# A change to a kernel

A Trainium2 kernel in raw Bass for eight cores. Each change is traced through the code before it is run; then its result is given, and at the end why.

## The inputs

From the reference program:

~~~python
kernel_name = 'mk_adj_ffn_d2_adj_r2_f52f26'
~~~

The reference program's inputs, by name, type and shape, before any split over the cores:

~~~text
x: float32 [64, 128, 128]
adj: float32 [64, 128, 128]
L0_gnn_eps: float32 [1]
L0_gnn_W1: float32 [128, 256]
L0_gnn_b1: float32 [256]
L0_gnn_W2: float32 [256, 128]
L0_gnn_b2: float32 [128]
L0_ffn_Wg: float32 [128, 8]
L0_ffn_bg: float32 [8]
L0_ffn_W1: float32 [8, 128, 256]
L0_ffn_b1: float32 [8, 256]
L0_ffn_W2: float32 [8, 256, 128]
L0_ffn_b2: float32 [8, 128]
L1_gnn_W1: float32 [5, 128, 256]
L1_gnn_b1: float32 [5, 256]
L1_gnn_W2: float32 [5, 256, 128]
L1_gnn_b2: float32 [5, 128]
L1_gnn_fusion_w: float32 [5]
L1_ffn_router_w: float32 [8, 128]
L1_ffn_w1: float32 [8, 128, 128]
L1_ffn_b1: float32 [8, 128]
L1_ffn_w2: float32 [8, 128, 128]
L1_ffn_b2: float32 [8, 128]
~~~

## The kernel

This version passes the check below. Parts that the changes do not touch are left out, as marked.

~~~python
from contextlib import ExitStack
import concourse.bass as bass
from concourse import mybir
F32 = mybir.dt.float32
F32R = mybir.dt.float32r
BF16 = mybir.dt.bfloat16
ALU = mybir.AluOpType
ACT = mybir.ActivationFunctionType
AX = mybir.AxisListType.X
P = 128
CORES = 8
B = 64 // CORES
SIZES = (2, 4, 2)
GROUPS = len(SIZES)
FROM = [sum(SIZES[:n]) for n in range(GROUPS)]
T = max(SIZES) * P
E = 8
HALVES = 2
C0 = E * HALVES
C1 = E
QUARTERS = 4
QUARTER = C0 * P // QUARTERS
STAGED = 2 * QUARTERS
Z_RING = 3
RING = 6
ROWS1 = 32
SOON = 2
LAG = 4
WARM = 20
PARTS = 3
ONES = PARTS * E
NODES = [list(range(25)), [0, 1, 2, 3, 4, 5, 6, 7, 8], [0, 9, 10, 11, 12, 13, 14], [6, 7, 8, 12, 13, 14],
         [3, 4, 5, 9, 10, 11]]
FIRST = [sum(len(n) for n in NODES[:k]) for k in range(len(NODES))]
USED = sum(len(n) for n in NODES)
S = 64
PAIRS = B // 2
EPS = 1e-5
PHASES = [(0, n) for n in range(GROUPS)] + [(1, n) for n in range(GROUPS)]
CHUNKS = [(p, layer, n, t) for p, (layer, n) in enumerate(PHASES) for t in range(C1 if layer else C0)]
ENDS = [sum(C1 if layer else C0 for layer, _ in PHASES[:p + 1]) for p in range(len(PHASES))]
L1_FROM = GROUPS * C0
PIECE = QUARTERS * QUARTER
PIECES = [(n, e, PIECE // (SIZES[n] * P)) for n in range(GROUPS) for e in range(0, E, PIECE // (SIZES[n] * P))]
TINY = {"ident": (P,), "eps": (1,)}
SMALL = {"g0_w1": (2 * P,), "g0_w2": (2, P), "g0_b1": (2,), "g0_b2": (P,),
         "gate_w": (2, E), "gate_b": (E,), "rank": (E,), "shut_rows": (E,), "e0_b1": (C0,)}
MIDDLE = {"e_b2": (2, P), "part_rows": (PARTS,), "fuse_w": (5,), "slot_group": (5,), "slot_token": (2, P)}
LATE = {"g1_w1": (5, 2, P), "g1_w2": (5, 2, P), "g1_b1": (2, S), "g1_b2": (P,), "e1_b1": (C1,)}
PLACES = [
    ("stats1", 1, 2), ("split", 5, 5), ("norm1", 1, 6), ("split", 7, 7), ("xt0", 1, 7), ("split", 6, 7),
    ("block", 0, 12), ("fuse_w", 0, 15), ("split", 3, 15), ("gate", 1, 16), ("gate_order", 1, 17),
    ("block_scale", 0, 18), ("stats0", 2, 22), ("block_turn", 0, 22), ("block_tok", 0, 23), ("norm0", 2, 24),
    ("b2", 0, 27), ("rows0", 1, 29), ("agg0", 2, 32), ("hid0", 2, 33), ("fuse_w_end", 0, 37), ("x1", 2, 37),
    ("y0_copy", 0, 39), ("stats1", 2, 39), ("norm1", 2, 39), ("split", 8, 41), ("xt0", 2, 43), ("back0", 0, 43),
    ("stats2", 0, 43), ("split", 9, 44), ("norm2", 0, 45), ("split", 10, 47), ("agg1", 0, 47), ("gate", 2, 47),
    ("hid1", 0, 49), ("gate_order", 2, 50), ("supp_t", 0, 51), ("supp", 0, 53), ("split", 11, 53), ("rows0", 2, 53),
    ("conv", 0, 54), ("fuse", 0, 56), ("stats3", 0, 56), ("norm3", 0, 57), ("xt1", 0, 60), ("route", 0, 63),
    ("route_order", 0, 68), ("y0_copy", 1, 69), ("tokens", 0, 70), ("route_end", 0, 70), ("back0", 1, 72),
    ("stats2", 1, 73), ("rows1", 0, 73), ("norm2", 1, 75), ("agg1", 1, 82), ("hid1", 1, 84), ("supp_t", 1, 88),
    ("supp", 1, 90), ("conv", 1, 92), ("fuse", 1, 92), ("stats3", 1, 94), ("norm3", 1, 99), ("xt1", 1, 103),
    ("back0", 2, 103), ("y0_copy", 2, 103), ("stats2", 2, 104), ("route", 1, 105), ("route_order", 1, 107),
    ("route_end", 1, 108), ("norm2", 2, 108), ("rows1", 1, 111), ("agg1", 2, 111), ("hid1", 2, 112),
    ("tokens", 1, 113), ("supp_t", 2, 114), ("supp", 2, 115), ("conv", 2, 116), ("fuse", 2, 117), ("stats3", 2, 117),
    ("norm3", 2, 119), ("xt1", 2, 120), ("tokens", 2, 120), ("route", 2, 121), ("route_order", 2, 122),
    ("y1_copy", 0, 122), ("route_end", 2, 124), ("rows1", 2, 126), ("y1_copy", 1, 131), ("back1", 0, 140),
    ("y1_copy", 2, 146), ("back1", 1, 148), ("back1", 2, 151),
]
BESIDE = {}
for step, group, place in PLACES:
    BESIDE.setdefault(place, []).append((step, group))
SPLITS = [0, 1, QUARTERS, 2] + [i for c in sorted(BESIDE) for step, i in BESIDE[c] if step == "split"]
def size(shape):
    n = 1
    for d in shape:
        n = n * d
    return n
def graphs(n):
    return range(FROM[n], FROM[n] + SIZES[n])
def gs(n):
    return slice(FROM[n], FROM[n] + SIZES[n])
def pairs(n):
    return slice(FROM[n] // 2, (FROM[n] + SIZES[n]) // 2)
def tok(n):
    return slice(FROM[n] * P, (FROM[n] + SIZES[n]) * P)
def width(n):
    return SIZES[n] * P
def program(nc, a, kept, out):
    ctx = ExitStack()
    with ctx:
        def sb(name, shape, dt=F32):
            return ctx.enter_context(nc.sbuf_tensor(name, shape, dt))
        def psum(name):
            return ctx.enter_context(nc.psum_tensor(name, [P, T], F32))
        def sem(name):
            return ctx.enter_context(nc.semaphore(name))
# ... lines 97 to 119 left out
        warm = sb("warm", [P, T], BF16)
        eps_col = sb("eps_col", [P, 1])
        pow_half = sb("pow_half", [P, max(PAIRS, *SIZES)])
        table_warm = sb("table_warm", [P, 1])
        pow_base = sb("pow_base", [P, max(5, *SIZES)])
        gate_part = sb("gate_part", [P, 2, 2, E], F32R)
        stage = sb("stage", [P, STAGED, QUARTER])
        w_hi = sb("w_hi", [P, 3, C0 * P], F32R)
        w_lo = sb("w_lo", [P, 3, C0 * P], F32R)
        b2_rest = sb("b2_rest", [P, P])
        b2_rest2 = sb("b2_rest2", [P, P])
        b2_part = sb("b2_part", [P, PARTS, P], BF16)
        b2_mix = sb("b2_mix", [P, PARTS, P])
        e0_b2 = sb("e0_b2", [P, P], BF16)
        shut = sb("shut", [P, E, P], BF16)
        fuse = sb("fuse", [P, 2, P])
        fw = [sb(f"fw{n}", [P, 5]) for n in range(4)]
        fw_col = [sb(f"fw_col{n}", [P, 1]) for n in range(4)]
        x_in = sb("x_in", [P, B, P])
# ... lines 139 to 164 left out
        chosen = sb("chosen", [P, B, E])
        first = sb("first", [P, B, E])
        second = sb("second", [P, B, E])
        picked = sb("picked", [P, B, E])
        total = sb("total", [P, B])
        per_total = sb("per_total", [P, B])
        rows = [sb("rows0", [P, B, P], BF16), sb("rows1", [P, B, ROWS1])]
        rows_t = [sb("rows_t0", [P, B * P], BF16), sb("rows_t1", [ROWS1, B * P])]
        hid = sb("hid", [P, RING, T])
        h_hi = sb("h_hi", [P, RING, T], F32R)
        h_lo = sb("h_lo", [P, RING, T], F32R)
        block = sb("block", [P, PAIRS, P])
        degree = sb("degree", [P, PAIRS])
        no_degree = sb("no_degree", [P, PAIRS])
        safe_degree = sb("safe_degree", [P, PAIRS])
        raised = sb("raised", [P, PAIRS])
        has_degree = sb("has_degree", [P, PAIRS])
        dinv = sb("dinv", [P, PAIRS])
        block_row = sb("block_row", [P, PAIRS, P])
        norm_t = sb("norm_t", [P, PAIRS, P])
        norm_tok = sb("norm_tok", [P, 2, PAIRS, S])
        agg1 = sb("agg1", [P, B, S])
        hid1 = sb("hid1", [P, 2, B, S])
        supp_t = sb("supp_t", [P, B, S])
        supp = sb("supp", [P, PAIRS, P])
# ... lines 190 to 195 left out
        def bank0(n):
            return (pa, pb, pa)[n]
        def bank1(n):
            return (pb, pa, pb)[n]
        names = """tiny_loaded small_loaded middle_loaded late_loaded block_loaded table_loaded
            warm_set pool_consts consts_set bf16_consts gate_w_hi gate_w_lo eps_done w_hi_done w_lo_done
            b2_step e0_b2_done fuse_step fuse_d fuse_pow fuse_done
            adj_done x_b2_done agg0_ps agg0_done hid0_ps hid0_done x1_ps x1_done
            xt_ps0 xt_ps1 xt_hi0 xt_hi1 xt_lo0 xt_lo1 score_ps0 score_ps1 score_done0 score_done1 score_b_done
            pick_step0 pick_step1 order_step0 order_step1 chosen_done soft_d soft_e soft_step
            rows_done0 rows_done1 rows_ps0 rows_ps1 rows_t0 rows_t1
            z_ready gelu_done hi_done0 hi_done1 lo_done0 lo_done1 y_done weighted_done
            y_copied back0_ps back1_ps x2_done out_done
            block_eye deg_step deg_pow dinv_done block_row_done norm_ps norm_t_done tok_ps norm_tok_done
            agg1_ps agg1_done hid1_ps hid1_b_done hid1_done supp_t_ps supp_t_done supp_ps supp_done
            conv_ps conv_b_done conv_done fuse_ps x3_done x3_tokens_done""".split()
        s = {n: sem(n) for n in names}
        ln = [{k: sem(f"ln{n}_{k}") for k in ("stats", "moments", "var", "rstd", "normed")} for n in range(4)]
        def weight(m):
            n, _, experts = PIECES[m]
            place = stage[:, m % 2 * QUARTERS:(m % 2 + 1) * QUARTERS, :]
            return place.rearrange("p q c -> p (q c)").rearrange("p (e t) -> p e t", e=experts)
        def last_of(m):
            n, e, experts = PIECES[m]
            return n * C1 + e + experts
        x_loaded = [sem(f"x_loaded{n}") for n in range(GROUPS)]
        adj_loaded = [sem(f"adj_loaded{n}") for n in range(GROUPS)]
        w_loaded = [sem(f"w_loaded{n}") for n in range(3 * QUARTERS)]
        rows_stored = [sem(f"rows_stored{n}") for n in range(GROUPS)]
        weight_loaded = [[sem(f"weight_loaded{m}_{k}") for k in range(2)] for m in range(len(PIECES))]
        stored = [sem(f"stored{n}") for n in range(GROUPS)]
        def after(eng, name, value):
            if value > 0:
                eng.wait_ge(s[name], value)
        def wide(ap, dim, n):
            return ap.unsqueeze(dim).to_broadcast([*ap.shape[:dim], n, *ap.shape[dim:]])
        def flat(ap):
            return ap.rearrange("p b d -> p (b d)")
        def chain(eng, name, base):
            done = [base]
            def link(ins, wait=True):
                done[0] = done[0] + 1
                ins.then_inc(s[name], 1)
                if wait:
                    eng.wait_ge(s[name], done[0])
            return link
        block_ctx = ctx.enter_context(nc.Block())
        def run_beside(steps, place):
            for step, n in BESIDE.get(place, ()):
                if step in steps:
                    steps[step](n)
        @block_ctx.sync
        def _(sp):
            def load_group(n):
                sp.dma_start(x_in[:, gs(n), :], a["x"][:, gs(n), :]).then_inc(x_loaded[n], 16)
                sp.dma_start(adj[:, gs(n), :], a["adj"][:, gs(n), :]).then_inc(adj_loaded[n], 16)
            def load_quarter(i):
                name, k, q = ("e0_w1", "e0_w2", "e1_w")[i // QUARTERS], i // QUARTERS, i % QUARTERS
                at = slice(q * QUARTER, (q + 1) * QUARTER)
                sp.dma_start(stage[:, i % STAGED, :], a[name][:, at]).then_inc(w_loaded[i], 16)
            load_group(0)
            for i in range(2):
                load_quarter(i)
            load_group(1)
            for i in range(2, QUARTERS):
                load_quarter(i)
            sp.dma_start(middle[:, :], a["middle"]).then_inc(s["middle_loaded"], 16)
            sp.dma_start(block[:, :, :], a["block"]).then_inc(s["block_loaded"], 16)
            for i in range(QUARTERS, 2 * QUARTERS):
                load_quarter(i)
            sp.dma_start(late_in[:, :], a["late"]).then_inc(s["late_loaded"], 16)
            load_group(2)
            for i in range(STAGED, 3 * QUARTERS):
                sp.wait_ge(s["w_lo_done"], SPLITS.index(i - STAGED) + 1)
                load_quarter(i)
            sp.wait_ge(s["w_lo_done"], 3 * QUARTERS)
            for m, (n, e, experts) in enumerate(PIECES):
                if e == 0:
                    sp.wait_ge(s["rows_t1"], n + 1)
                    sp.dma_start(kept[:, tok(n)], rows_t[1][0:E, tok(n)]).then_inc(rows_stored[n], 16)
                    sp.wait_ge(rows_stored[n], 16)
                if m >= 2:
                    sp.wait_ge(s["weighted_done"], last_of(m - 2))
                for k, (at, end) in enumerate(((0, SOON), (SOON, experts))):
                    sp.dma_start(weight(m)[:, at:end, :],
                                 kept[e + at:e + end, tok(n)].unsqueeze(0).to_broadcast([P, end - at, width(n)]))\
                        .then_inc(weight_loaded[m][k], 16)
            for n in range(GROUPS):
                sp.wait_ge(s["out_done"], n + 1)
                sp.dma_start(out[:, gs(n), :], x_out[:, gs(n), :]).then_inc(stored[n], 16)
            for n in range(GROUPS):
                sp.wait_ge(stored[n], 16)
        @block_ctx.scalar
        def _(act):
            def copy(dst, src):
                return nc.scalar.activation(dst, src, ACT.Copy)
            def gelu(c):
                p, layer, n, t = CHUNKS[c]
                act.wait_ge(s["z_ready"], c + 1)
                after(act, f"lo_done{c % 2}", (c - RING) // 2 + 1)
                bias = (e1_b1 if layer else e0_b1)[:, t:t + 1]
                nc.scalar.activation(hid[:, c % RING, 0:width(n)], z[c % Z_RING][:, 0:width(n)], ACT.Gelu, bias=bias)\
                    .then_inc(s["gelu_done"], 1)
            def hi(c):
                n = CHUNKS[c][2]
                if c < L1_FROM:
                    act.wait_ge(s["gelu_done"], c + 1)
                else:
                    act.wait_ge(s["weighted_done"], c - L1_FROM + 1)
                after(act, "y_done", c - RING + 1)
                copy(h_hi[:, c % RING, 0:width(n)], hid[:, c % RING, 0:width(n)]).then_inc(s["hi_done1"], 1)
            def agg0(n):
                act.wait_ge(s["agg0_ps"], n + 1)
                after(act, "hid0_ps", n * HALVES)
                copy(agg0_t[:, 0:width(n)], bank0(n)[:, 0:width(n)]).then_inc(s["agg0_done"], 1)
            def hid0(n):
                after(act, "x1_ps", n)
                for c in range(HALVES):
                    act.wait_ge(s["hid0_ps"], n * HALVES + c + 1)
                    nc.scalar.activation(hid0_t[:, c, 0:width(n)], (pc if c else bank0(n))[:, 0:width(n)], ACT.Relu,
                                         bias=g0_b1[:, c:c + 1])\
                        .then_inc(s["hid0_done"], 1)
            def xt(k, n):
                act.wait_ge(s[f"xt_ps{k}"], n + 1)
                copy(xt_hi[k][:, tok(n)], (bank1 if k else bank0)(n)[:, 0:width(n)]).then_inc(s[f"xt_hi{k}"], 1)
            def rows_copy(k, n):
                act.wait_ge(s[f"rows_ps{k}"], n + 1)
                src = bank1(n)[0:ROWS1, 0:width(n)] if k else bank0(n)[:, :].bitcast(BF16)[:, 0:width(n)]
                copy(rows_t[k][:, tok(n)], src)\
                    .then_inc(s[f"rows_t{k}"], 1)
            def y_copy(p):
                n = PHASES[p][1]
                act.wait_ge(s["y_done"], ENDS[p])
                if p >= 2:
                    layer, m = PHASES[p - 2]
                    act.wait_ge(s[f"back{layer}_ps"], m + 1)
                copy(y_t[:, p % 2, 0:width(n)], acc[p % 2][:, 0:width(n)]).then_inc(s["y_copied"], 1)
            def block_tok(_):
                act.wait_ge(s["tok_ps"], 1)
                copy(norm_tok[:, :, :, :].rearrange("p a b c -> p (a b c)"), pa[:, 0:B * S])\
                    .then_inc(s["norm_tok_done"], 1)
            def slots(bank, n):
                return bank[:, 0:SIZES[n] * S].rearrange("p (b n) -> p b n", b=SIZES[n])[:, :, 0:USED]
            def agg1_copy(n):
                act.wait_ge(s["agg1_ps"], n + 1)
                copy(agg1[:, gs(n), 0:USED], slots(bank1(n), n)).then_inc(s["agg1_done"], 1)
            def hid1_relu(n):
                act.wait_ge(s["hid1_b_done"], n + 1)
                nc.scalar.activation(hid1[:, :, gs(n), 0:USED], hid1[:, :, gs(n), 0:USED], ACT.Relu)\
                    .then_inc(s["hid1_done"], 1)
            def supp_t_copy(n):
                act.wait_ge(s["supp_t_ps"], n + 1)
                copy(supp_t[:, gs(n), 0:USED], slots(bank1(n), n)).then_inc(s["supp_t_done"], 1)
            def supp_copy(n):
                act.wait_ge(s["supp_ps"], n + 1)
                copy(flat(supp[:, pairs(n), :]), bank1(n)[:, 0:SIZES[n] // 2 * P]).then_inc(s["supp_done"], 1)
            def conv_relu(n):
                act.wait_ge(s["conv_b_done"], n + 1)
                nc.scalar.activation(conv[:, pairs(n), :], conv[:, pairs(n), :], ACT.Relu)\
                    .then_inc(s["conv_done"], 1)
            def split(i):
                k, at = i // QUARTERS, slice(i % QUARTERS * QUARTER, (i % QUARTERS + 1) * QUARTER)
                act.wait_ge(w_loaded[i], 16)
                copy(w_hi[:, k, at], stage[:, i % STAGED, :]).then_inc(s["w_hi_done"], 1)
            steps = {"agg0": agg0, "hid0": hid0, "xt0": lambda n: xt(0, n), "xt1": lambda n: xt(1, n),
                     "rows0": lambda n: rows_copy(0, n), "rows1": lambda n: rows_copy(1, n),
                     "y0_copy": y_copy, "y1_copy": lambda n: y_copy(GROUPS + n), "block_tok": block_tok,
                     "agg1": agg1_copy, "hid1": hid1_relu, "supp_t": supp_t_copy, "supp": supp_copy,
                     "conv": conv_relu, "split": split}
            act.dma_start(tiny[:, :], a["tiny"]).then_inc(s["tiny_loaded"], 16)
            act.dma_start(small[:, :], a["small"]).then_inc(s["small_loaded"], 16)
            act.wait_ge(s["pool_consts"], 1)
            nc.scalar.activation(table_warm[:, :], pow_half[:, 0:1], ACT.Gelu).then_inc(s["table_loaded"], 1)
            act.wait_ge(s["tiny_loaded"], 16)
            copy(identb[:, :], ident[:, :]).then_inc(s["bf16_consts"], 1)
            act.wait_ge(s["small_loaded"], 16)
            copy(gate_part[:, :, 0, :], gate_w[:, :, :]).then_inc(s["gate_w_hi"], 1)
            agg0(0)
            split(0)
            split(1)
            hid0(0)
            copy(shut[:, :, :], wide(shut_rows[:, :], 2, P)).then_inc(s["bf16_consts"], 1)
            agg0(1)
            split(QUARTERS)
            xt(0, 0)
            hid0(1)
            split(2)
            rows_copy(0, 0)
            for c in range(len(CHUNKS) + LAG):
                if c < len(CHUNKS):
                    gelu(c)
                run_beside(steps, 2 * c)
                if c % 2 == 0 and 0 < c <= len(CHUNKS):
                    hi(c - 1)
                run_beside(steps, 2 * c + 1)
        @block_ctx.gpsimd
        def _(pool):
            def hi(c):
                n = CHUNKS[c][2]
                if c < L1_FROM:
                    pool.wait_ge(s["gelu_done"], c + 1)
                else:
                    pool.wait_ge(s["weighted_done"], c - L1_FROM + 1)
                after(pool, "y_done", c - RING + 1)
                nc.gpsimd.tensor_scalar(h_hi[:, c % RING, 0:width(n)], hid[:, c % RING, 0:width(n)], 1.0, 0.0,
                                        ALU.mult, ALU.add).then_inc(s["hi_done0"], 1)
            def lo(c):
                w = width(CHUNKS[c][2])
                pool.wait_ge(s["hi_done1"], c // 2 + 1)
                nc.gpsimd.tensor_tensor(h_lo[:, c % RING, 0:w], hid[:, c % RING, 0:w],
                                        h_hi[:, c % RING, 0:w].bitcast(F32), ALU.subtract).then_inc(s["lo_done1"], 1)
            def rstd_pow(k, n):
                pool.wait_ge(ln[k]["var"], n + 1)
                nc.gpsimd.tensor_tensor(rstd[k][:, gs(n)], var_eps[k][:, gs(n)], pow_half[:, 0:SIZES[n]], ALU.pow)\
                    .then_inc(ln[k]["rstd"], 1)
            def x_b2_add(n):
                pool.wait_ge(ln[0]["normed"], n + 1)
                nc.gpsimd.tensor_tensor(x_in[:, gs(n), :], x_in[:, gs(n), :], wide(g0_b2[:, :], 1, SIZES[n]), ALU.add)\
                    .then_inc(s["x_b2_done"], 1)
            def x3_tokens_add(n):
                pool.wait_ge(ln[3]["normed"], n + 1)
                nc.gpsimd.tensor_tensor(x3_tokens[:, gs(n), :], x3[:, gs(n), :], normed[3][:, gs(n), :], ALU.add)\
                    .then_inc(s["x3_tokens_done"], 1)
            def fuse_pow(_):
                pool.wait_ge(s["fuse_d"], 1)
                nc.gpsimd.tensor_tensor(fw[2][:, :], pow_base[:, 0:5], fw[1][:, :], ALU.pow).then_inc(s["fuse_pow"], 1)
            def degree_pow(_):
                pool.wait_ge(s["deg_step"], 3)
                nc.gpsimd.tensor_tensor(raised[:, :], safe_degree[:, :], pow_half[:, 0:PAIRS], ALU.pow)\
                    .then_inc(s["deg_pow"], 1)
            def route_pow(n):
                pool.wait_ge(s["soft_d"], n + 1)
                nc.gpsimd.tensor_tensor(power[:, gs(n)], pow_base[:, 0:SIZES[n]], exponent[:, gs(n)], ALU.pow)\
                    .then_inc(s["soft_e"], 1)
            steps = {"stats0": lambda n: rstd_pow(0, n), "norm0": x_b2_add, "stats1": lambda n: rstd_pow(1, n),
                     "stats2": lambda n: rstd_pow(2, n), "stats3": lambda n: rstd_pow(3, n), "fuse_w": fuse_pow,
                     "block": degree_pow, "route": route_pow, "tokens": x3_tokens_add}
            nc.gpsimd.memset(pow_half[:, :], -0.5).then_inc(s["pool_consts"], 1)
            nc.gpsimd.memset(pow_base[:, :], 2.718281828459045).then_inc(s["pool_consts"], 1)
            pool.wait_ge(s["pool_consts"], 2)
            for k in range(2):
                nc.gpsimd.memset(rows[k][:, :, :], 0.0).then_inc(s["consts_set"], 1)
            rstd_pow(0, 0)
            pool.wait_ge(s["consts_set"], 2)
            nc.gpsimd.memset(rows[0][:, :, ONES:ONES + E], 1.0).then_inc(s["consts_set"], 1)
            pool.wait_ge(s["small_loaded"], 16)
            x_b2_add(0)
            rstd_pow(0, 1)
            nc.gpsimd.memset(supp_t[:, :, :], 0.0).then_inc(s["consts_set"], 1)
            rstd_pow(1, 0)
            x_b2_add(1)
            for c in range(len(CHUNKS) + LAG):
                if c % 2 == 0 and c < L1_FROM:
                    hi(c)
                run_beside(steps, 2 * c)
                if c % 2 == 0 and 0 < c <= len(CHUNKS):
                    lo(c - 1)
                if c % 2 == 1 and c > L1_FROM and c <= len(CHUNKS):
                    hi(c - 1)
                run_beside(steps, 2 * c + 1)
        @block_ctx.vector
        def _(dve):
            V = nc.vector
            def lo(c):
                w = width(CHUNKS[c][2])
                dve.wait_ge(s["hi_done0"], c // 2 + 1)
                V.tensor_tensor(h_lo[:, c % RING, 0:w], hid[:, c % RING, 0:w], h_hi[:, c % RING, 0:w].bitcast(F32),
                                ALU.subtract).then_inc(s["lo_done0"], 1)
            def weigh(c):
                p, layer, n, t = CHUNKS[c]
                w = width(n)
                dve.wait_ge(s["gelu_done"], c + 1)
                m = [k for k, piece in enumerate(PIECES) if piece[0] == n and piece[1] <= t][-1]
                t = t - PIECES[m][1]
                if t in (0, SOON):
                    dve.wait_ge(weight_loaded[m][1 if t else 0], 16)
                V.tensor_tensor(hid[:, c % RING, 0:w], hid[:, c % RING, 0:w], weight(m)[:, t, :], ALU.mult)\
                    .then_inc(s["weighted_done"], 1)
            def norm_stats(k, n, src):
                if k:
# ... lines 476 to 484 left out
            def norm_apply(k, n, src):
                dve.wait_ge(ln[k]["rstd"], n + 1)
                for b in graphs(n):
                    last = V.tensor_scalar(normed[k][:, b, :], src[:, b, :], mean_var[k][:, b, 0:1], rstd[k][:, b:b + 1],
                                           ALU.subtract, ALU.mult)
                last.then_inc(ln[k]["normed"], 1)
            def stats0(n):
                dve.wait_ge(x_loaded[n], 16)
                norm_stats(0, n, x_in)
            def adj_eye(n):
                dve.wait_ge(adj_loaded[n], 16)
                V.scalar_tensor_tensor(out=adj[:, gs(n), :], in0=wide(ident[:, :], 1, SIZES[n]), scalar=eps_col[:, 0:1],
                                       in1=adj[:, gs(n), :], op0=ALU.mult, op1=ALU.add).then_inc(s["adj_done"], 1)
            def norm0(n):
                adj_eye(n)
                norm_apply(0, n, x_in)
            def x1_add(n):
                dve.wait_ge(s["x1_ps"], n + 1)
                dve.wait_ge(s["x_b2_done"], n + 1)
                V.tensor_tensor(flat(x1[:, gs(n), :]), bank0(n)[:, 0:width(n)], flat(x_in[:, gs(n), :]), ALU.add)\
                    .then_inc(s["x1_done"], 1)
            def xt_rest(k, n):
                dve.wait_ge(s[f"xt_hi{k}"], n + 1)
                V.tensor_tensor(xt_lo[k][:, tok(n)], (bank1 if k else bank0)(n)[:, 0:width(n)],
                                xt_hi[k][:, tok(n)].bitcast(F32), ALU.subtract).then_inc(s[f"xt_lo{k}"], 1)
            def rank_scores(k, n):
                g, at = SIZES[n], gs(n)
# ... lines 512 to 514 left out
                if k:
                    V.tensor_tensor(exponent[:, at], sorted_scores[1][:, at, 1], sorted_scores[1][:, at, 0],
                                    ALU.subtract).then_inc(s["soft_d"], 1)
                second_best = sorted_scores[k][:, at, 1:2].to_broadcast([P, g, E])
                link(V.tensor_tensor(reaches[k][:, at, :], score[k][:, at, :], second_best, ALU.is_ge), wait=False)
# ... lines 520 to 523 left out
            def order_scores(k, n):
                link = chain(dve, f"order_step{k}", FROM[n])
                for b in graphs(n):
                    link(V.max(sorted_order[k][:, b, :], order[k][:, b, :]), wait=(b == graphs(n)[-1]))
            def gate(n):
                g, at = SIZES[n], gs(n)
                dve.wait_ge(s["score_ps0"], n + 1)
                parts = bank0(n)[:, 0:2 * g * E].rearrange("p (b a e) -> p b a e", b=g, a=2)
                V.tensor_tensor(score_b[:, at, :], parts[:, :, 0, :], wide(gate_b[:, :], 1, g), ALU.add)\
                    .then_inc(s["score_b_done"], 1)
                dve.wait_ge(s["score_b_done"], n + 1)
                V.tensor_tensor(score[0][:, at, :], parts[:, :, 1, :], score_b[:, at, :], ALU.add)\
                    .then_inc(s["score_done0"], 1)
                dve.wait_ge(s["score_done0"], n + 1)
                rank_scores(0, n)
            def gate_order(n):
                g, at = SIZES[n], gs(n)
                order_scores(0, n)
                V.tensor_tensor(rows[0][:, at, 0:ONES].rearrange("p b (k e) -> p b k e", k=PARTS),
                                wide(order[0][:, at, :], 2, PARTS),
                                sorted_order[0][:, at, 1:2].unsqueeze(2).to_broadcast([P, g, PARTS, E]), ALU.is_ge)\
                    .then_inc(s["rows_done0"], 1)
            def route(n):
                g, at = SIZES[n], gs(n)
                dve.wait_ge(s["score_ps1"], n + 1)
                parts = bank1(n)[:, 0:2 * g * E].rearrange("p (b a e) -> p b e a", b=g, a=2)
                V.tensor_reduce(score[1][:, at, :], parts, AX, ALU.add).then_inc(s["score_done1"], 1)
                dve.wait_ge(s["score_done1"], n + 1)
                rank_scores(1, n)
            def route_order(n):
                g, at = SIZES[n], gs(n)
                order_scores(1, n)
                for place, dst in ((1, chosen), (0, first)):
                    V.tensor_tensor(dst[:, at, :], order[1][:, at, :],
                                    sorted_order[1][:, at, place:place + 1].to_broadcast([P, g, E]), ALU.is_ge)\
                        .then_inc(s["chosen_done"], 1)
# ... lines 560 to 572 left out
            def x2_add(n):
                dve.wait_ge(s["back0_ps"], n + 1)
                V.tensor_tensor(flat(x2[:, gs(n), :]), bank1(n)[:, 0:width(n)], flat(x1[:, gs(n), :]), ALU.add)\
                    .then_inc(s["x2_done"], 1)
            def x3_add(n):
                dve.wait_ge(s["fuse_ps"], n + 1)
                V.tensor_tensor(flat(x3[:, gs(n), :]), bank1(n)[:, 0:width(n)], flat(x2[:, gs(n), :]), ALU.add)\
                    .then_inc(s["x3_done"], 1)
            def out_add(n):
                dve.wait_ge(s["back1_ps"], n + 1)
                dve.wait_ge(s["x3_tokens_done"], n + 1)
                V.tensor_tensor(flat(x_out[:, gs(n), :]), pa[:, 0:width(n)], flat(x3_tokens[:, gs(n), :]), ALU.add)\
                    .then_inc(s["out_done"], 1)
            def block_prepare(_):
                dve.wait_ge(s["block_loaded"], 16)
                V.tensor_tensor(block[:, :, :], block[:, :, :], wide(ident[:, :], 1, PAIRS), ALU.add)\
                    .then_inc(s["block_eye"], 1)
                dve.wait_ge(s["block_eye"], 1)
                link = chain(dve, "deg_step", 0)
                link(V.tensor_reduce(degree[:, :], block[:, :, :], AX, ALU.add))
                link(V.tensor_scalar(no_degree[:, :], degree[:, :], 0.0, None, ALU.is_equal))
                V.tensor_tensor(safe_degree[:, :], degree[:, :], no_degree[:, :], ALU.add).then_inc(s["deg_step"], 1)
# ... lines 595 to 603 left out
            def block_turn(_):
                dve.wait_ge(s["norm_ps"], 1)
                V.tensor_tensor(norm_t[:, :, :], pa[:, 0:PAIRS * P].rearrange("p (a n) -> p a n", a=PAIRS),
                                wide(dinv[:, :], 2, P), ALU.mult).then_inc(s["norm_t_done"], 1)
            def hid1_bias(n):
                g = SIZES[n]
                dve.wait_ge(s["hid1_ps"], n + 1)
                for c in range(2):
                    last = V.tensor_tensor(hid1[:, c, gs(n), 0:USED],
                                           bank1(n)[:, c * g * S:(c + 1) * g * S].rearrange("p (b n) -> p b n", b=g)
                                           [:, :, 0:USED], wide(g1_b1[:, c, 0:USED], 1, g), ALU.add)
                last.then_inc(s["hid1_b_done"], 1)
            def conv_bias(n):
                q = SIZES[n] // 2
                dve.wait_ge(s["conv_ps"], n + 1)
                dve.wait_ge(s["block_row_done"], 1)
                V.tensor_tensor(conv[:, pairs(n), :], bank1(n)[:, 0:q * P].rearrange("p (a d) -> p a d", a=q),
                                wide(g1_b2[:, :], 1, q), ALU.add).then_inc(s["conv_b_done"], 1)
            def split(i):
                k, at = i // QUARTERS, slice(i % QUARTERS * QUARTER, (i % QUARTERS + 1) * QUARTER)
                dve.wait_ge(s["w_hi_done"], SPLITS.index(i) + 1)
                V.tensor_tensor(w_lo[:, k, at], stage[:, i % STAGED, :], w_hi[:, k, at].bitcast(F32), ALU.subtract)\
                    .then_inc(s["w_lo_done"], 1)
            def split_b2(_):
                dve.wait_ge(s["middle_loaded"], 16)
# ... lines 629 to 637 left out
                V.scalar_tensor_tensor(out=e0_b2[:, :], in0=b2_part[:, 2, :], scalar=part_rows[:, 2:3],
                                       in1=b2_mix[:, 1, :], op0=ALU.mult, op1=ALU.add).then_inc(s["e0_b2_done"], 1)
            def fuse_start(_):
                dve.wait_ge(s["middle_loaded"], 16)
                link = chain(dve, "fuse_step", 0)
                link(V.tensor_reduce(fw_col[0][:, :], fuse_w[:, :], AX, ALU.max))
                V.tensor_scalar(fw[1][:, :], fuse_w[:, :], fw_col[0][:, 0:1], None, ALU.subtract)\
                    .then_inc(s["fuse_d"], 1)
# ... lines 646 to 667 left out
            dve.wait_ge(s["tiny_loaded"], 16)
            V.tensor_scalar(eps_col[:, :], eps_in[:, :], 1.0, None, ALU.add).then_inc(s["eps_done"], 1)
            dve.wait_ge(s["eps_done"], 1)
            norm0(0)
            dve.wait_ge(s["gate_w_hi"], 1)
            V.tensor_tensor(gate_part[:, :, 1, :], gate_w[:, :, :], gate_part[:, :, 0, :].bitcast(F32), ALU.subtract)\
                .then_inc(s["gate_w_lo"], 1)
            stats0(1)
            split(0)
            norm0(1)
            x1_add(0)
            norm_stats(1, 0, x1)
            split(1)
            norm_apply(1, 0, x1)
            xt_rest(0, 0)
            split(QUARTERS)
            gate(0)
            dve.wait_ge(s["consts_set"], 3)
            gate_order(0)
            split(2)
            x1_add(1)
            for c in range(len(CHUNKS) + LAG):
                if L1_FROM < c <= len(CHUNKS):
                    weigh(c - 1)
                run_beside(steps, 2 * c)
                if c % 2 == 1 and c < L1_FROM:
                    lo(c - 1)
                if c % 2 == 0 and L1_FROM + 2 <= c <= len(CHUNKS) + 1:
                    lo(c - 2)
                run_beside(steps, 2 * c + 1)
        @block_ctx.tensor
        def _(pe):
            mm = nc.tensor.matmul
            def three(dst, w_hi_, w_lo_, x_hi_, x_lo_, first_=True, last_=True):
                mm(dst, w_hi_, x_hi_, start=first_, stop=False)
                mm(dst, w_hi_, x_lo_, start=False, stop=False)
                return mm(dst, w_lo_, x_hi_, start=False, stop=last_)
            def expert_w(part, third, at):
                return part[:, third, at * P:(at + 1) * P]
            split_seen = [0]
            def weights(third, chunk):
                done = SPLITS.index(third * QUARTERS + chunk * P // QUARTER) + 1
                if done > split_seen[0]:
                    pe.wait_ge(s["w_lo_done"], done)
                    split_seen[0] = done
            def z_mm(c):
                p, layer, n, t = CHUNKS[c]
                dst = z[c % Z_RING][:, 0:width(n)]
                if t == 0:
                    pe.wait_ge(s[f"xt_lo{layer}"], n + 1)
                weights(2 if layer else 0, t)
                after(pe, "gelu_done", c - Z_RING + 1)
                k = 2 if layer else 0
                last = three(dst, expert_w(w_hi, k, t), expert_w(w_lo, k, t), xt_hi[layer][:, tok(n)],
                             xt_lo[layer][:, tok(n)], last_=bool(layer))
                if layer:
                    last.then_inc(s["z_ready"], 1)
            def shut_mm(c):
                p, layer, n, t = CHUNKS[c]
                if t == 0:
                    pe.wait_ge(s["rows_t0"], n + 1)
                mm(z[c % Z_RING][:, 0:width(n)], shut[:, t // HALVES, :], rows_t[0][:, tok(n)], start=False, stop=True)\
                    .then_inc(s["z_ready"], 1)
            def y_mm(c):
                p, layer, n, t = CHUNKS[c]
                w, ring = width(n), c % RING
                dst, at = acc[p % 2][:, 0:w], tok(n)
                if t == 0 and p >= 2:
                    pe.wait_ge(s["y_copied"], p - 1)
                weights(2 if layer else 1, t + (C1 if layer else 0))
                pe.wait_ge(s[f"lo_done{c % 2}"], c // 2 + 1)
                if t == C0 - 1 and not layer:
                    if n == 0:
                        pe.wait_ge(s["e0_b2_done"], 1)
                    mm(dst, e0_b2[:, :], rows_t[0][:, at], start=False, stop=False)
                if t == C1 - 1 and layer:
                    mm(dst, e_b2[0:ROWS1, 1, :], rows_t[1][:, at], start=False, stop=False)
                k, col = (2, C1 + t) if layer else (1, t)
                last = three(dst, expert_w(w_hi, k, col), expert_w(w_lo, k, col), h_hi[:, ring, 0:w], h_lo[:, ring, 0:w],
                             first_=(t == 0), last_=(t == (C1 if layer else C0) - 1))
                last.then_inc(s["y_done"], 1)
            def turn(ps, src, blocks, done):
                for b in range(blocks):
                    last = nc.tensor.transpose(ps[:, b * P:(b + 1) * P], src(b), ident[:, :])
                last.then_inc(s[done], 1)
            def agg0(n):
                pe.wait_ge(ln[0]["normed"], n + 1)
                pe.wait_ge(s["adj_done"], n + 1)
                if n == 2:
                    pe.wait_ge(s["norm_tok_done"], 1)
                for k, b in enumerate(graphs(n)):
                    last = mm(bank0(n)[:, k * P:(k + 1) * P], normed[0][:, b, :], adj[:, b, :], start=True, stop=True)
                last.then_inc(s["agg0_ps"], 1)
            def hid0(n):
                pe.wait_ge(s["agg0_done"], n + 1)
                for c in range(HALVES):
                    if c:
                        after(pe, "hid0_done", n * HALVES)
                    mm((pc if c else bank0(n))[:, 0:width(n)], g0_w1[:, c * P:(c + 1) * P], agg0_t[:, 0:width(n)],
                       start=True, stop=True)\
                        .then_inc(s["hid0_ps"], 1)
            def x1_mm(n):
                pe.wait_ge(s["hid0_done"], n * HALVES + HALVES)
                for k, b in enumerate(graphs(n)):
                    for c in range(HALVES):
                        last = mm(bank0(n)[:, k * P:(k + 1) * P], hid0_t[:, c, k * P:(k + 1) * P], g0_w2[:, c, :],
                                  start=(c == 0), stop=(c == HALVES - 1))
                last.then_inc(s["x1_ps"], 1)
            def xt_mm(k, n):
                norm = 3 if k else 1
                pe.wait_ge(ln[norm]["normed"], n + 1)
                turn((bank1 if k else bank0)(n), lambda b: normed[norm][:, FROM[n] + b, :], SIZES[n], f"xt_ps{k}")
            def score_mm(k, n):
                ps = (bank1 if k else bank0)(n)
                pe.wait_ge(s[f"xt_lo{k}"], n + 1)
                for j, b in enumerate(graphs(n)):
                    dst, at = ps[:, j * 2 * E:(j + 1) * 2 * E], slice(b * P, (b + 1) * P)
                    mm(dst, xt_hi[k][:, at], gate_part[:, k, :, :].rearrange("d a e -> d (a e)"), start=True, stop=False)
                    last = mm(dst[:, 0:E], xt_lo[k][:, at], gate_part[:, k, 0, :], start=False, stop=True)
                last.then_inc(s[f"score_ps{k}"], 1)
            def rows_mm(k, n):
                ps = bank1(n)[0:ROWS1, :] if k else bank0(n)[:, :].bitcast(BF16)
                pe.wait_ge(s[f"rows_done{k}"], n + 1)
                for j, b in enumerate(graphs(n)):
                    last = nc.tensor.transpose(ps[:, j * P:(j + 1) * P], rows[k][:, b, :], ident[:, :] if k else identb[:, :])
                last.then_inc(s[f"rows_ps{k}"], 1)
            def back0(n):
                pe.wait_ge(s["y_copied"], n + 1)
                if n == 0:
                    pe.wait_ge(s["rows_t0"], 2)
                elif n == 1:
                    pe.wait_ge(s["rows_t0"], 3)
                else:
                    pe.wait_ge(s["rows_t1"], 1)
                turn(bank1(n), lambda b: y_t[:, n % 2, b * P:(b + 1) * P], SIZES[n], "back0_ps")
            def back1(n):
                p = GROUPS + n
                pe.wait_ge(s["y_copied"], p + 1)
                if n == 0:
                    pe.wait_ge(s["rows_t1"], 2)
                else:
                    pe.wait_ge(s["out_done"], n)
                turn(pa, lambda b: y_t[:, p % 2, b * P:(b + 1) * P], SIZES[n], "back1_ps")
            def block_turn(_):
                pe.wait_ge(s["block_row_done"], 1)
                pe.wait_ge(s["rows_t0"], 1)
                turn(pa, lambda q: block_row[:, q, :], PAIRS, "norm_ps")
            def block_tok(_):
                pe.wait_ge(s["norm_t_done"], 1)
                pe.wait_ge(s["middle_loaded"], 16)
                for p in range(2):
                    last = mm(pa[:, p * PAIRS * S:(p + 1) * PAIRS * S].rearrange("t (a n) -> t a n", a=PAIRS),
                              slot_token[:, p, :], norm_t[:, :, p * S:(p + 1) * S], start=True, stop=True)
                last.then_inc(s["tok_ps"], 1)
            def agg1_mm(n):
                pe.wait_ge(ln[2]["normed"], n + 1)
                pe.wait_ge(s["norm_tok_done"], 1)
                for k, b in enumerate(graphs(n)):
                    last = mm(bank1(n)[:, k * S:(k + 1) * S], normed[2][:, b, :], norm_tok[:, b % 2, b // 2, :],
                              start=True, stop=True)
                last.then_inc(s["agg1_ps"], 1)
# ... lines 829 to 848 left out
            def supp_mm(n):
                pe.wait_ge(s["supp_t_done"], n + 1)
                pe.wait_ge(s["consts_set"], 4)
                turn(bank1(n), lambda q: supp_t[:, FROM[n] + 2 * q:FROM[n] + 2 * q + 2, :]
                     .rearrange("d b n -> d (b n)"), SIZES[n] // 2, "supp_ps")
            def conv_mm(n):
                pe.wait_ge(s["supp_done"], n + 1)
                for k, q in enumerate(range(FROM[n] // 2, (FROM[n] + SIZES[n]) // 2)):
                    last = mm(bank1(n)[:, k * P:(k + 1) * P], norm_t[:, q, :], supp[:, q, :], start=True, stop=True)
                last.then_inc(s["conv_ps"], 1)
            def fuse_mm(n):
                pe.wait_ge(s["conv_done"], n + 1)
                if n == 0:
                    pe.wait_ge(s["fuse_done"], 1)
                for k, b in enumerate(graphs(n)):
                    last = mm(bank1(n)[:, k * P:(k + 1) * P], fuse[:, b % 2, :], conv[:, b // 2, :], start=True, stop=True)
                last.then_inc(s["fuse_ps"], 1)
# ... lines 866 to 897 left out
def constants():
# ... lines 899 to 915 left out
    return {"ident": ident,
            "rank": np.tile(np.arange(E, 0, -1, dtype=np.float32), (P, 1)),
# ... lines 918 to 921 left out
    def rows(name):
        return np.broadcast_to(v[name].reshape(1, -1), (P, v[name].size))
# ... lines 924 to 939 left out
    w2 = v["L1_ffn_w2"].transpose(1, 0, 2).reshape(P, E * P)
# ... lines 941 to 963 left out
def kernel(**inputs):
# ... lines 965 to 977 left out
    for name, value in per_core[0].items():
        args[name[3:]] = nc.dram_tensor(name, value.shape, mybir.dt.from_np(value.dtype), kind="ExternalInput").ap()
    out = nc.dram_tensor("out_x", (P, B, P), F32, kind="ExternalOutput").ap()
    kept = nc.dram_tensor("router_weights", (E, B * P), F32, kind="Internal").ap()
# ... lines 982 to 985 left out
~~~

## The check

Each version is built for the chip and then run in the instruction-level simulator with its race detector on. The run must end, and the outputs must be finite and agree with the reference within bounds. A version can fail by a data race, a semaphore race, a deadlock, NaN or inf, wrong values, a read of memory that it has not written, or a refusal by the build. The simulator fills memory that was never written with NaN and refuses most reads of bytes that still belong to an earlier tile.

## Change 1, to the kernel above

~~~diff
--- before.py
+++ after.py
@@ -21,6 +21,7 @@
 QUARTERS = 4
 QUARTER = C0 * P // QUARTERS
 STAGED = 2 * QUARTERS
+W2_QUARTERS = [4, 5, 6, 7, 10, 11]
 Z_RING = 3
 RING = 6
 ROWS1 = 32
@@ -48,13 +49,13 @@
 MIDDLE = {"e_b2": (2, P), "part_rows": (PARTS,), "fuse_w": (5,), "slot_group": (5,), "slot_token": (2, P)}
 LATE = {"g1_w1": (5, 2, P), "g1_w2": (5, 2, P), "g1_b1": (2, S), "g1_b2": (P,), "e1_b1": (C1,)}
 PLACES = [
-    ("stats1", 1, 2), ("split", 5, 5), ("norm1", 1, 6), ("split", 7, 7), ("xt0", 1, 7), ("split", 6, 7),
+    ("stats1", 1, 2), ("norm1", 1, 6), ("xt0", 1, 7), ("split", 6, 7),
     ("block", 0, 12), ("fuse_w", 0, 15), ("split", 3, 15), ("gate", 1, 16), ("gate_order", 1, 17),
     ("block_scale", 0, 18), ("stats0", 2, 22), ("block_turn", 0, 22), ("block_tok", 0, 23), ("norm0", 2, 24),
     ("b2", 0, 27), ("rows0", 1, 29), ("agg0", 2, 32), ("hid0", 2, 33), ("fuse_w_end", 0, 37), ("x1", 2, 37),
     ("y0_copy", 0, 39), ("stats1", 2, 39), ("norm1", 2, 39), ("split", 8, 41), ("xt0", 2, 43), ("back0", 0, 43),
-    ("stats2", 0, 43), ("split", 9, 44), ("norm2", 0, 45), ("split", 10, 47), ("agg1", 0, 47), ("gate", 2, 47),
-    ("hid1", 0, 49), ("gate_order", 2, 50), ("supp_t", 0, 51), ("supp", 0, 53), ("split", 11, 53), ("rows0", 2, 53),
+    ("stats2", 0, 43), ("split", 9, 44), ("norm2", 0, 45), ("agg1", 0, 47), ("gate", 2, 47),
+    ("hid1", 0, 49), ("gate_order", 2, 50), ("supp_t", 0, 51), ("supp", 0, 53), ("rows0", 2, 53),
     ("conv", 0, 54), ("fuse", 0, 56), ("stats3", 0, 56), ("norm3", 0, 57), ("xt1", 0, 60), ("route", 0, 63),
     ("route_order", 0, 68), ("y0_copy", 1, 69), ("tokens", 0, 70), ("route_end", 0, 70), ("back0", 1, 72),
     ("stats2", 1, 73), ("rows1", 0, 73), ("norm2", 1, 75), ("agg1", 1, 82), ("hid1", 1, 84), ("supp_t", 1, 88),
@@ -69,7 +70,7 @@
 BESIDE = {}
 for step, group, place in PLACES:
     BESIDE.setdefault(place, []).append((step, group))
-SPLITS = [0, 1, QUARTERS, 2] + [i for c in sorted(BESIDE) for step, i in BESIDE[c] if step == "split"]
+SPLITS = [0, 1, 2] + [i for c in sorted(BESIDE) for step, i in BESIDE[c] if step == "split"]
 def size(shape):
     n = 1
     for d in shape:
@@ -126,6 +127,7 @@
         stage = sb("stage", [P, STAGED, QUARTER])
         w_hi = sb("w_hi", [P, 3, C0 * P], F32R)
         w_lo = sb("w_lo", [P, 3, C0 * P], F32R)
+        w2 = sb("w2", [P, C0 * P + C1 * P])
         b2_rest = sb("b2_rest", [P, P])
         b2_rest2 = sb("b2_rest2", [P, P])
         b2_part = sb("b2_part", [P, PARTS, P], BF16)
@@ -171,8 +173,6 @@
         rows = [sb("rows0", [P, B, P], BF16), sb("rows1", [P, B, ROWS1])]
         rows_t = [sb("rows_t0", [P, B * P], BF16), sb("rows_t1", [ROWS1, B * P])]
         hid = sb("hid", [P, RING, T])
-        h_hi = sb("h_hi", [P, RING, T], F32R)
-        h_lo = sb("h_lo", [P, RING, T], F32R)
         block = sb("block", [P, PAIRS, P])
         degree = sb("degree", [P, PAIRS])
         no_degree = sb("no_degree", [P, PAIRS])
@@ -204,7 +204,7 @@
             xt_ps0 xt_ps1 xt_hi0 xt_hi1 xt_lo0 xt_lo1 score_ps0 score_ps1 score_done0 score_done1 score_b_done
             pick_step0 pick_step1 order_step0 order_step1 chosen_done soft_d soft_e soft_step
             rows_done0 rows_done1 rows_ps0 rows_ps1 rows_t0 rows_t1
-            z_ready gelu_done hi_done0 hi_done1 lo_done0 lo_done1 y_done weighted_done
+            z_ready gelu_done y_done weighted_done
             y_copied back0_ps back1_ps x2_done out_done
             block_eye deg_step deg_pow dinv_done block_row_done norm_ps norm_t_done tok_ps norm_tok_done
             agg1_ps agg1_done hid1_ps hid1_b_done hid1_done supp_t_ps supp_t_done supp_ps supp_done
@@ -252,7 +252,12 @@
             def load_quarter(i):
                 name, k, q = ("e0_w1", "e0_w2", "e1_w")[i // QUARTERS], i // QUARTERS, i % QUARTERS
                 at = slice(q * QUARTER, (q + 1) * QUARTER)
-                sp.dma_start(stage[:, i % STAGED, :], a[name][:, at]).then_inc(w_loaded[i], 16)
+                if i in W2_QUARTERS:
+                    to = W2_QUARTERS.index(i) * QUARTER
+                    dst = w2[:, to:to + QUARTER]
+                else:
+                    dst = stage[:, i % STAGED, :]
+                sp.dma_start(dst, a[name][:, at]).then_inc(w_loaded[i], 16)
             load_group(0)
             for i in range(2):
                 load_quarter(i)
@@ -266,9 +271,10 @@
             sp.dma_start(late_in[:, :], a["late"]).then_inc(s["late_loaded"], 16)
             load_group(2)
             for i in range(STAGED, 3 * QUARTERS):
-                sp.wait_ge(s["w_lo_done"], SPLITS.index(i - STAGED) + 1)
+                if i not in W2_QUARTERS:
+                    sp.wait_ge(s["w_lo_done"], SPLITS.index(i - STAGED) + 1)
                 load_quarter(i)
-            sp.wait_ge(s["w_lo_done"], 3 * QUARTERS)
+            sp.wait_ge(s["w_lo_done"], len(SPLITS))
             for m, (n, e, experts) in enumerate(PIECES):
                 if e == 0:
                     sp.wait_ge(s["rows_t1"], n + 1)
@@ -292,18 +298,10 @@
             def gelu(c):
                 p, layer, n, t = CHUNKS[c]
                 act.wait_ge(s["z_ready"], c + 1)
-                after(act, f"lo_done{c % 2}", (c - RING) // 2 + 1)
+                after(act, "y_done", c - RING + 1)
                 bias = (e1_b1 if layer else e0_b1)[:, t:t + 1]
                 nc.scalar.activation(hid[:, c % RING, 0:width(n)], z[c % Z_RING][:, 0:width(n)], ACT.Gelu, bias=bias)\
                     .then_inc(s["gelu_done"], 1)
-            def hi(c):
-                n = CHUNKS[c][2]
-                if c < L1_FROM:
-                    act.wait_ge(s["gelu_done"], c + 1)
-                else:
-                    act.wait_ge(s["weighted_done"], c - L1_FROM + 1)
-                after(act, "y_done", c - RING + 1)
-                copy(h_hi[:, c % RING, 0:width(n)], hid[:, c % RING, 0:width(n)]).then_inc(s["hi_done1"], 1)
             def agg0(n):
                 act.wait_ge(s["agg0_ps"], n + 1)
                 after(act, "hid0_ps", n * HALVES)
@@ -376,7 +374,6 @@
             hid0(0)
             copy(shut[:, :, :], wide(shut_rows[:, :], 2, P)).then_inc(s["bf16_consts"], 1)
             agg0(1)
-            split(QUARTERS)
             xt(0, 0)
             hid0(1)
             split(2)
@@ -385,25 +382,9 @@
                 if c < len(CHUNKS):
                     gelu(c)
                 run_beside(steps, 2 * c)
-                if c % 2 == 0 and 0 < c <= len(CHUNKS):
-                    hi(c - 1)
                 run_beside(steps, 2 * c + 1)
         @block_ctx.gpsimd
         def _(pool):
-            def hi(c):
-                n = CHUNKS[c][2]
-                if c < L1_FROM:
-                    pool.wait_ge(s["gelu_done"], c + 1)
-                else:
-                    pool.wait_ge(s["weighted_done"], c - L1_FROM + 1)
-                after(pool, "y_done", c - RING + 1)
-                nc.gpsimd.tensor_scalar(h_hi[:, c % RING, 0:width(n)], hid[:, c % RING, 0:width(n)], 1.0, 0.0,
-                                        ALU.mult, ALU.add).then_inc(s["hi_done0"], 1)
-            def lo(c):
-                w = width(CHUNKS[c][2])
-                pool.wait_ge(s["hi_done1"], c // 2 + 1)
-                nc.gpsimd.tensor_tensor(h_lo[:, c % RING, 0:w], hid[:, c % RING, 0:w],
-                                        h_hi[:, c % RING, 0:w].bitcast(F32), ALU.subtract).then_inc(s["lo_done1"], 1)
             def rstd_pow(k, n):
                 pool.wait_ge(ln[k]["var"], n + 1)
                 nc.gpsimd.tensor_tensor(rstd[k][:, gs(n)], var_eps[k][:, gs(n)], pow_half[:, 0:SIZES[n]], ALU.pow)\
@@ -445,22 +426,11 @@
             rstd_pow(1, 0)
             x_b2_add(1)
             for c in range(len(CHUNKS) + LAG):
-                if c % 2 == 0 and c < L1_FROM:
-                    hi(c)
                 run_beside(steps, 2 * c)
-                if c % 2 == 0 and 0 < c <= len(CHUNKS):
-                    lo(c - 1)
-                if c % 2 == 1 and c > L1_FROM and c <= len(CHUNKS):
-                    hi(c - 1)
                 run_beside(steps, 2 * c + 1)
         @block_ctx.vector
         def _(dve):
             V = nc.vector
-            def lo(c):
-                w = width(CHUNKS[c][2])
-                dve.wait_ge(s["hi_done0"], c // 2 + 1)
-                V.tensor_tensor(h_lo[:, c % RING, 0:w], hid[:, c % RING, 0:w], h_hi[:, c % RING, 0:w].bitcast(F32),
-                                ALU.subtract).then_inc(s["lo_done0"], 1)
             def weigh(c):
                 p, layer, n, t = CHUNKS[c]
                 w = width(n)
@@ -680,7 +650,6 @@
             split(1)
             norm_apply(1, 0, x1)
             xt_rest(0, 0)
-            split(QUARTERS)
             gate(0)
             dve.wait_ge(s["consts_set"], 3)
             gate_order(0)
@@ -690,10 +659,6 @@
                 if L1_FROM < c <= len(CHUNKS):
                     weigh(c - 1)
                 run_beside(steps, 2 * c)
-                if c % 2 == 1 and c < L1_FROM:
-                    lo(c - 1)
-                if c % 2 == 0 and L1_FROM + 2 <= c <= len(CHUNKS) + 1:
-                    lo(c - 2)
                 run_beside(steps, 2 * c + 1)
         @block_ctx.tensor
         def _(pe):
@@ -705,6 +670,7 @@
             def expert_w(part, third, at):
                 return part[:, third, at * P:(at + 1) * P]
             split_seen = [0]
+            w2_seen = set()
             def weights(third, chunk):
                 done = SPLITS.index(third * QUARTERS + chunk * P // QUARTER) + 1
                 if done > split_seen[0]:
@@ -734,18 +700,23 @@
                 dst, at = acc[p % 2][:, 0:w], tok(n)
                 if t == 0 and p >= 2:
                     pe.wait_ge(s["y_copied"], p - 1)
-                weights(2 if layer else 1, t + (C1 if layer else 0))
-                pe.wait_ge(s[f"lo_done{c % 2}"], c // 2 + 1)
+                quarter = (C0 * layer + t) * P // QUARTER
+                if quarter not in w2_seen:
+                    pe.wait_ge(w_loaded[W2_QUARTERS[quarter]], 16)
+                    w2_seen.add(quarter)
+                if layer:
+                    pe.wait_ge(s["weighted_done"], c - L1_FROM + 1)
+                else:
+                    pe.wait_ge(s["gelu_done"], c + 1)
                 if t == C0 - 1 and not layer:
                     if n == 0:
                         pe.wait_ge(s["e0_b2_done"], 1)
                     mm(dst, e0_b2[:, :], rows_t[0][:, at], start=False, stop=False)
                 if t == C1 - 1 and layer:
                     mm(dst, e_b2[0:ROWS1, 1, :], rows_t[1][:, at], start=False, stop=False)
-                k, col = (2, C1 + t) if layer else (1, t)
-                last = three(dst, expert_w(w_hi, k, col), expert_w(w_lo, k, col), h_hi[:, ring, 0:w], h_lo[:, ring, 0:w],
-                             first_=(t == 0), last_=(t == (C1 if layer else C0) - 1))
-                last.then_inc(s["y_done"], 1)
+                col = (C0 * layer + t) * P
+                mm(dst, w2[:, col:col + P], hid[:, ring, 0:w], start=(t == 0), stop=(t == (C1 if layer else C0) - 1))\
+                    .then_inc(s["y_done"], 1)
             def turn(ps, src, blocks, done):
                 for b in range(blocks):
                     last = nc.tensor.transpose(ps[:, b * P:(b + 1) * P], src(b), ident[:, :])
~~~

### Trace

1. The hunks in diff order.
   - `W2_QUARTERS = [4, 5, 6, 7, 10, 11]` is added.
   - `PLACES` loses ("split", 5, 5), ("split", 7, 7), ("split", 10, 47) and ("split", 11, 53).
   - `SPLITS` loses its leading `QUARTERS` entry.
   - `w2` of [P, 3072] F32 is added to SBUF, while `h_hi` and `h_lo` go.
   - Semaphores `hi_done0/1` and `lo_done0/1` go.
   - `load_quarter` sends listed quarters to `w2` and the others to `stage`.
   - The SP reload wait becomes conditional, and the final wait is `len(SPLITS)`.
   - ACT `gelu` waits on `y_done` in place of `lo_done`. ACT `hi` and the prologue `split(QUARTERS)` go.
   - Pool `hi` and `lo` go. DVE `lo` and the prologue `split(QUARTERS)` go.
   - PE `y_mm` becomes one F32 matmul on `w2` and `hid`, with waits on `w_loaded`, `weighted_done` or `gelu_done`, and a new set `w2_seen`.

2. Space. Removed per partition: 2 × 6 × 512 × 4 = 24576 bytes. Added: 3072 × 4 = 12288 bytes. The total shrinks, so space raises no concern.

3. Mapping of `w2`. QUARTER = 16 × 128 / 4 = 512. Quarters 4..7 land at columns 0, 512, 1024 and 1536. Quarters 10 and 11 land at 2048 and 2560. In `y_mm`, layer 0 with t = 0 gives `quarter` 0 and waits on `w_loaded[4]`; t = 7 gives 1 and `w_loaded[5]`; t = 15 gives 3 and `w_loaded[7]`. Layer 1 with t = 0 gives 16 × 128 // 512 = 4, hence `w_loaded[10]`, and column 2048; t = 7 gives 5, hence `w_loaded[11]`. The old code read column C1 + t = 8..15 of third 2, which is quarters 10 and 11 of the same source. Each column is written and waited for before its first read.

4. Operands of the new matmul. Stationary [128, 128] F32, moving [128, width] F32 with width at most 512, output F32. 512 fp32 values fill one 2 KiB bank, the limit that the Trainium skill's PSUM page gives for one matmul. `start=(t == 0)` opens the group, the bias matmuls with `start=False` come before the last product, and `stop` is on that last product. The accumulation order is kept.

5. `hid` reuse. Could `gelu(c)` overwrite a slot that the PE still reads? `after(act, "y_done", c - RING + 1)` for c = 6 waits for y_done ≥ 1, i.e. `y_mm(0)`; for c = 50 it waits for 45, i.e. `y_mm(44)`; for c = 71 for 66, i.e. `y_mm(65)`. That chunk is the previous owner of the slot. In layer 1, `weigh` rewrites in place after `gelu_done`, and `y_mm` waits for `weighted_done` ≥ c − 47. With c = 48 that is 1, with c = 71 it is 24, and the DVE loop runs `weigh` for chunks 48..71. The slot is ordered on all three engines.

6. Could the later wait in `gelu` block the chain? `gelu(c)` needs `y_mm(c - 6)`, which in layer 0 needs only `gelu_done` ≥ c − 5. `z_mm(c)` needs `gelu_done` ≥ c − 2. The PE main loop is left out, so its exact interleaving is not visible; no printed line makes chunk c − 6 depend on chunk c. In layer 1, `weigh(c - 6)` needs `gelu_done` of an earlier chunk and a weight DMA, which for m >= 2 waits on still older `weighted_done` and for the first piece of each group on `rows_t1`. No cycle shows.

7. The split list. The new `PLACES` is read entry by entry for "split": place 7 holds 6, place 15 holds 3, place 41 holds 8, place 44 holds 9. The retained text is `("stats1", 1, 2), ("norm1", 1, 6), ("xt0", 1, 7), ("split", 6, 7),`. So `SPLITS` = [0, 1, 2, 6, 3, 8, 9], of length 7. The lookups in `weights` need third 0 quarters 0..3 and third 2 quarters 8 and 9; all exist. `SPLITS.index(3)` + 1 = 5 matches the fifth `w_lo_done` increment if DVE runs the places in order. The numbering is consistent, and the SP wait of 7 is reachable provided that split 6 runs.

8. Is the retained split 6 harmless? Quarter 6 is in `W2_QUARTERS`, so `load_quarter(6)` computes `to` = 2 × 512 and writes `w2[:, 1024:1536]`. It no longer writes `stage[:, 6, :]`. On ACT, `steps` contains `"split": split`, and `run_beside(steps, 2 * c + 1)` at c = 3 reaches place 7. `split(6)` then sets k = 1, at = 1024:1536, passes `act.wait_ge(w_loaded[6], 16)` because the `w2` transfer incremented that semaphore, and runs `copy(w_hi[:, k, at], stage[:, i % STAGED, :])` with 6 % 8 = 6.

9. Who has written stage slot 6 by then? The other quarters sent to `stage` are 0, 1, 2, 3 in slots 0..3, then 8 in slot 0 and 9 in slot 1. Slots 4..7 are otherwise written only by the `weight(m)` transfers with odd m, whose place is `stage[:, 4:8, :]`. Those are issued after `sp.wait_ge(s["w_lo_done"], len(SPLITS))`, a value of 7 that itself needs the DVE half of split 6. So slot 6 has no writer before the ACT copy on any schedule. The copy reads 512 fp32 values per partition that were never written.

10. Does anything shield the read? The result goes to `w_hi[:, 1, 1024:1536]`, and DVE `split(6)` would subtract the same unwritten slot into `w_lo`. In the printed PE code third 1 is no longer read: `z_mm` uses k = 0 or 2 and `y_mm` uses `w2`. The bad bytes therefore do not flow into the output. The read itself still executes, and the check counts it.

11. Remaining places. Stage slots 0 and 1 are reloaded by quarters 8 and 9 after `w_lo_done` ≥ 1 and ≥ 2, and DVE `split` waits on `w_hi_done` first, so both readers are finished. Quarters 10 and 11 go to untouched `w2` columns and need no wait. The piece transfers come after all seven splits. No printed line uses `hi_done` or `lo_done` any longer; the left-out regions cannot be checked for it.

12. Weighing. Data path, operand shapes, slot reuse and semaphore counts hold. The leftover ("split", 6, 7) makes ScalarE copy `stage[:, 6, :]` before anything has written it, with certainty and early, at chunk 3. The forecast is a failure by a read of never-written memory; because the simulator fills such bytes with NaN, the nearest alternative report is a NaN on the way.

Verdict before the run: it reads memory that it has not written, or goes out of bounds (chance of passing: 6 in 100).

### Result

The version read memory that it had not written, or went out of bounds.

~~~text
RuntimeError: Attempt to read data for sbuf tensor stage (id: 17) accessed memory that's uninitialized
~~~

## Trying a fix

Steps 8 and 9 of the trace found this fault. The message names the tensor stage: the leftover ("split", 6, 7) copies slot 6, while load_quarter(6) now fills w2. A repair can drop that entry; SPLITS, both split engines and the len(SPLITS) wait follow from PLACES.

~~~diff
--- before.py
+++ after.py
@@ -50,5 +50,5 @@
 LATE = {"g1_w1": (5, 2, P), "g1_w2": (5, 2, P), "g1_b1": (2, S), "g1_b2": (P,), "e1_b1": (C1,)}
 PLACES = [
-    ("stats1", 1, 2), ("norm1", 1, 6), ("xt0", 1, 7), ("split", 6, 7),
+    ("stats1", 1, 2), ("norm1", 1, 6), ("xt0", 1, 7),
     ("block", 0, 12), ("fuse_w", 0, 15), ("split", 3, 15), ("gate", 1, 16), ("gate_order", 1, 17),
     ("block_scale", 0, 18), ("stats0", 2, 22), ("block_turn", 0, 22), ("block_tok", 0, 23), ("norm0", 2, 24),
~~~

SPLITS becomes [0, 1, 2, 3, 8, 9]. Both engines run six splits in that order, the SP wait asks for six, and every quarter that weights looks up is present. Each remaining split reads a slot that its own quarter filled. The risk is a fault that the early stop hid: the PE order is left out, and the F32 products on w2 and hid have not run yet. That risk looks small. Chance of passing: 88 in 100.

The patched version passed the check.

The run confirms that without the leftover split the version builds, ends and agrees with the reference under the check; it was not run on a chip. The patch cures the fault and gives up nothing of the change: third 1 of `w_hi` has no printed reader. The forecast's "have not run yet" is unproven: ACT reaches split 6 after `gelu(3)`, and the PE order is left out. The six DVE splits rest partly on left-out lines too.

## Why change 1 failed

A wait on a load's semaphore shows that the transfer landed, not that it landed in the buffer about to be read. The rule comes from the code and the message. Before the change `load_quarter(6)` filled the slot before that wait was met. On a chip (not run) the garbage would reach only third 1 of `w_hi` and `w_lo`, which no printed matmul reads, so likely only the checker objects.

The trace in hindsight. The forecast was right. Steps 8 and 9 decided it. Two wordings are loose: step 1 calls the `QUARTERS` entry of `SPLITS` leading, but it stood third, and step 6 says that `y_mm` in layer 0 needs only `gelu_done`, but the printed code also makes it wait at some chunks on `w_loaded`, `y_copied` and `e0_b2_done`.

Step 6 rested on the left-out PE loop, and step 11 left open whether left-out lines still use the removed semaphores. The patched version, which differs by one entry, bears on both: it builds and ends without deadlock under the check. It also supports steps 3 to 5 on the new matmul and the reuse of `hid`.

To carry over. When a load is redirected to a new buffer, list every step still scheduled for that index, also in tables such as `PLACES`; a wait on the load's semaphore can pass although the old buffer was never filled.
